# A change to a kernel

A Trainium2 kernel in Tile for eight cores. Each change is traced through the code before it is run; then its result is given, and at the end why.

## The inputs

From the reference program:

~~~python
kernel_name = 'mk_adaln_d1_jaxref_r8_be4a76'
~~~

The reference program's inputs, by name, type and shape, before any split over the cores:

~~~text
L0_attn_x: bfloat16 [32, 256, 128]
L0_attn_Wg: bfloat16 [128, 128]
L0_attn_bg: bfloat16 [128]
L0_attn_Wv: bfloat16 [128, 128]
L0_attn_bv: bfloat16 [128]
L0_attn_Wd: bfloat16 [128, 128]
L0_attn_bd: bfloat16 [128]
L0_ffn_gate_w: bfloat16 [8, 128]
L0_ffn_gate_b: bfloat16 [8]
L0_ffn_w1: bfloat16 [8, 128, 512]
L0_ffn_b1: bfloat16 [8, 512]
L0_ffn_w2: bfloat16 [8, 512, 128]
L0_ffn_b2: bfloat16 [8, 128]
L0_c: bfloat16 [32, 128]
L0_wmod: bfloat16 [128, 768]
~~~

## The kernel

This version passes the check below.

~~~python
from concourse import mybir
from concourse.libnrt import (PhysicalAddress, get_dma_mask_from_physical,
                              logical_to_physical_core_id)
F32 = mybir.dt.float32
BF = mybir.dt.bfloat16
ALU = mybir.AluOpType
ACT = mybir.ActivationFunctionType
GROUPS = [list(range(8))]
NB = 4
K = 3
def input_shard_spec():
    ax = ("core_a", "core_b", "hbm")
    return {"L0_attn_x": (ax, None, None), "L0_c": (ax, None)}
ORDER = (
    (58, 0), (109, 0), (65, 0), (88, 0), (95, 0), (69, 0), (71, 0), (77, 0), (90, 0), (89, 0), (59, 0), (1,
    0), (0, 0), (8, 0), (3, 0), (111, 0), (2, 0), (105, 0), (9, 0), (64, 0), (103, 0), (4, 0), (84, 0), (11,
    0), (68, 0), (10, 0), (5, 0), (94, 0), (62, 0), (12, 0), (14, 0), (7, 0), (13, 0), (86, 0), (6, 0), (17,
    0), (22, 0), (25, 0), (106, 0), (15, 0), (30, 0), (23, 0), (18, 0), (16, 0), (82, 0), (24, 0), (19, 0),
    (31, 1), (28, 0), (27, 0), (20, 0), (134, 0), (21, 0), (32, 0), (26, 0), (29, 0), (136, 0), (133, 0), (33,
    0), (35, 0), (34, 0), (135, 0), (37, 0), (290, 0), (39, 0), (44, 0), (36, 0), (112, 0), (38, 0), (81, 0),
    (291, 1), (184, 0), (40, 0), (137, 0), (107, 0), (72, 0), (41, 0), (185, 1), (114, 0), (80, 0), (138, 0),
    (76, 0), (100, 0), (96, 0), (85, 0), (92, 0), (42, 0), (43, 0), (45, 0), (139, 0), (75, 0), (46, 0), (61,
    0), (140, 1), (141, 0), (48, 0), (47, 0), (142, 0), (116, 0), (50, 0), (131, 0), (49, 0), (97, 0), (87,
    0), (143, 1), (51, 0), (115, 0), (187, 0), (52, 0), (132, 1), (145, 0), (53, 0), (146, 0), (63, 0), (91,
    0), (83, 0), (108, 0), (55, 0), (149, 1), (110, 0), (78, 0), (99, 0), (60, 0), (101, 0), (67, 0), (54, 0),
    (151, 0), (189, 0), (186, 0), (144, 0), (56, 0), (237, 0), (188, 0), (152, 0), (104, 0), (57, 1), (238,
    0), (190, 0), (239, 0), (147, 0), (292, 0), (241, 0), (296, 0), (150, 0), (148, 0), (294, 0), (293, 0),
    (316, 0), (318, 0), (191, 0), (320, 0), (297, 0), (153, 0), (298, 0), (299, 0), (117, 0), (74, 0), (73,
    0), (66, 0), (295, 0), (118, 0), (154, 0), (317, 0), (119, 0), (155, 0), (156, 0), (321, 1), (121, 0),
    (319, 0), (157, 0), (322, 0), (300, 0), (158, 0), (323, 0), (301, 0), (159, 0), (120, 0), (304, 0), (160,
    0), (165, 0), (161, 0), (306, 0), (122, 0), (124, 0), (310, 0), (162, 0), (308, 0), (123, 0), (70, 0),
    (113, 0), (163, 0), (79, 0), (125, 0), (309, 0), (93, 0), (102, 0), (98, 0), (126, 0), (324, 0), (302, 0),
    (311, 0), (325, 0), (164, 0), (307, 0), (127, 0), (167, 1), (166, 0), (128, 0), (192, 0), (240, 0), (305,
    0), (193, 0), (168, 0), (326, 1), (129, 0), (312, 0), (194, 0), (169, 0), (313, 0), (130, 0), (242, 0),
    (328, 0), (243, 0), (314, 0), (332, 0), (244, 0), (329, 0), (330, 0), (333, 1), (334, 0), (303, 0), (331,
    0), (170, 0), (342, 0), (171, 0), (348, 0), (335, 0), (172, 0), (346, 0), (315, 0), (173, 0), (349, 1),
    (344, 0), (174, 0), (195, 0), (343, 0), (336, 0), (177, 0), (196, 0), (327, 0), (338, 0), (347, 0), (245,
    0), (339, 0), (175, 0), (337, 0), (176, 0), (246, 0), (345, 0), (197, 0), (178, 0), (198, 0), (199, 0),
    (247, 0), (340, 0), (370, 0), (200, 0), (374, 0), (202, 1), (371, 1), (372, 0), (201, 0), (356, 0), (375,
    0), (358, 0), (373, 1), (350, 0), (204, 0), (352, 0), (357, 0), (203, 0), (353, 0), (205, 0), (362, 0),
    (179, 0), (359, 0), (206, 0), (376, 0), (180, 0), (351, 0), (363, 0), (181, 1), (248, 0), (360, 0), (207,
    0), (208, 0), (377, 0), (209, 0), (249, 0), (210, 0), (251, 0), (361, 0), (211, 0), (252, 0), (378, 0),
    (213, 0), (212, 0), (255, 1), (381, 0), (214, 0), (380, 0), (218, 0), (215, 0), (250, 0), (354, 0), (257,
    0), (384, 0), (216, 0), (386, 0), (253, 0), (388, 0), (385, 0), (387, 1), (390, 0), (254, 0), (379, 0),
    (258, 0), (389, 0), (182, 0), (217, 0), (364, 0), (220, 1), (219, 0), (366, 0), (183, 0), (382, 0), (367,
    0), (391, 0), (341, 0), (365, 0), (256, 0), (221, 0), (368, 1), (392, 0), (222, 0), (394, 0), (259, 0),
    (420, 0), (355, 0), (393, 0), (421, 0), (261, 0), (406, 0), (260, 0), (408, 0), (407, 0), (412, 0), (409,
    1), (223, 0), (369, 0), (410, 0), (413, 0), (262, 0), (224, 0), (263, 0), (422, 0), (411, 0), (265, 0),
    (426, 0), (225, 0), (264, 0), (395, 0), (427, 0), (383, 0), (266, 0), (414, 0), (267, 0), (268, 0), (226,
    0), (415, 0), (271, 0), (396, 0), (424, 0), (227, 0), (423, 0), (434, 0), (269, 0), (425, 1), (440, 0),
    (436, 0), (441, 0), (438, 0), (230, 0), (270, 0), (228, 0), (416, 0), (273, 0), (229, 0), (439, 0), (428,
    0), (231, 0), (429, 0), (272, 0), (232, 0), (431, 0), (435, 0), (397, 0), (233, 0), (274, 0), (417, 0),
    (234, 0), (275, 0), (437, 0), (235, 0), (418, 0), (484, 0), (236, 0), (456, 0), (398, 1), (485, 0), (458,
    0), (457, 1), (460, 0), (459, 0), (462, 0), (399, 1), (470, 0), (461, 1), (472, 0), (471, 0), (488, 0),
    (400, 0), (419, 0), (473, 1), (276, 0), (401, 0), (474, 0), (489, 0), (430, 0), (277, 0), (442, 0), (463,
    0), (279, 0), (443, 0), (278, 0), (432, 0), (444, 0), (280, 0), (445, 0), (475, 0), (283, 0), (281, 0),
    (512, 0), (402, 0), (433, 0), (518, 0), (446, 1), (513, 1), (404, 0), (516, 0), (476, 0), (514, 0), (282,
    0), (403, 0), (519, 1), (490, 0), (517, 0), (447, 0), (464, 0), (465, 0), (284, 0), (477, 0), (405, 0),
    (467, 0), (285, 0), (466, 0), (515, 0), (286, 0), (478, 0), (468, 0), (448, 1), (481, 0), (287, 0), (491,
    0), (479, 0), (288, 0), (449, 1), (480, 0), (289, 0), (486, 0), (482, 0), (498, 0), (487, 0), (450, 0),
    (504, 0), (469, 0), (451, 0), (502, 0), (499, 1), (505, 0), (500, 0), (492, 0), (503, 1), (495, 0), (501,
    0), (494, 0), (483, 0), (493, 0), (506, 0), (452, 0), (496, 0), (507, 0), (509, 0), (454, 0), (508, 0),
    (497, 0), (539, 0), (545, 0), (453, 0), (510, 0), (543, 0), (541, 0), (520, 0), (544, 0), (522, 0), (540,
    1), (455, 0), (542, 0), (521, 0), (546, 1), (511, 0), (523, 0), (553, 0), (557, 0), (524, 0), (555, 0),
    (559, 0), (558, 0), (547, 0), (548, 0), (556, 1), (560, 0), (525, 0), (567, 0), (554, 0), (569, 0), (568,
    1), (570, 0), (573, 0), (561, 0), (550, 0), (574, 0), (562, 0), (549, 0), (571, 0), (537, 0), (526, 1),
    (572, 0), (564, 0), (563, 0), (527, 1), (538, 0), (575, 0), (576, 0), (552, 0), (551, 0), (530, 0), (528,
    0), (577, 0), (566, 1), (578, 0), (531, 0), (532, 0), (565, 0), (580, 1), (529, 0), (533, 0), (579, 0),
    (581, 0), (582, 0), (583, 0), (534, 0), (535, 0), (584, 0), (536, 0), (586, 0), (585, 0), (587, 0),
)
class Planner:
    OUT = {"PE": 200, "ACT": 190, "DVE": 180, "Pool": 110, "SP": 650, "DMA": 300, "LINK": 110}
    def __init__(self):
        self.ops, self.tags, self.ext = [], {}, {}
        self.due, self.step, self.after = 0, 1, 0
    def tag(self, name, bufs):
        self.tags[name] = bufs
    def ready(self, key, t):
        self.ext[key] = t
    def phase(self, due, step=1, after=0):
        self.due, self.step, self.after = due, step, after
    def op(self, options, reads=(), writes=(), alloc=()):
        self.ops.append(dict(opt=options, r=list(reads), w=list(writes), al=list(alloc),
                             p=self.due, nb=self.after, i=len(self.ops)))
        self.due += self.step
    def plan(self):
        ops = self.ops
        last_w, readers, users = {}, {}, {}
        slot_seq = {t: [] for t in self.tags}
        for o in ops:
            o["deps"] = set()
            for k in o["r"]:
                if k in last_w:
                    o["deps"].add(last_w[k])
            for k in o["w"]:
                if k in last_w:
                    o["deps"].add(last_w[k])
                o["deps"].update(readers.get(k, ()))
            for k in o["r"]:
                readers.setdefault(k, []).append(o["i"])
            for k in o["w"]:
                last_w[k], readers[k] = o["i"], []
            o["deps"].discard(o["i"])
            for k in set(o["r"]) | set(o["w"]):
                users.setdefault(k, set()).add(o["i"])
        end, eng_of, free, order, todo = {}, {}, {}, [], list(ops)
        def slot_ready(o):
            t = 0
            for tag, key in o["al"]:
                seq = slot_seq[tag]
                n = len(seq) - self.tags[tag]
                if n >= 0:
                    for u in users[seq[n]]:
                        if u not in end:
                            return None
                        t = max(t, end[u] + 100)
            return t
        while todo:
            cands = []
            for o in todo:
                if any(d not in end for d in o["deps"]):
                    continue
                s = slot_ready(o)
                if s is None:
                    continue
                base = max([s, o["nb"]] + [self.ext.get(k, 0) for k in o["r"]])
                pick = None
                for (e, d, fn) in o["opt"]:
                    d0 = d
                    rd = base
                    for q in o["deps"]:
                        lat = self.OUT[eng_of[q]]
                        if eng_of[q] == e and e in ("PE", "SP"):
                            lat = 0
                        rd = max(rd, end[q] + lat)
                    st = max(rd, free.get(e, 0))
                    if e == "PE":
                        d = d * (0.833 if st < 15500 else 0.53) + 10 + (60 if rd > free.get(e, 0) else 0)
                    if pick is None or st + d < pick[0]:
                        pick = (st + d, st, e, (o["i"], o["opt"].index((e, d0, fn))))
                cands.append((pick[1], o["p"], o, pick))
            assert cands, "planner stuck: " + str([(o["w"], o["al"]) for o in todo[:8]])
            best = None
            for e in {c[3][2] for c in cands}:
                mine = [c for c in cands if c[3][2] == e]
                t0 = min(c[0] for c in mine)
                c = min((c for c in mine if c[0] <= t0 + 40), key=lambda c: c[1])
                if best is None or (c[0], c[1]) < (best[0], best[1]):
                    best = c
            st, _, o, (en, _, e, fn) = best
            end[o["i"]], eng_of[o["i"]], free[e] = en, e, en
            for tag, key in o["al"]:
                slot_seq[tag].append(key)
            order.append((st, len(order), fn, e, en, o["w"]))
            todo.remove(o)
        order.sort(key=lambda q: (q[0], q[1]))
        self.order = order
        return [q[2] for q in order]
def kernel(tc, ins, outs):
    nc = tc.nc
    with (
        tc.sbuf_pool(name="const", bufs=1) as cp,
        tc.sbuf_pool(name="hid", bufs=1) as hp,
        tc.sbuf_pool(name="prod", bufs=1) as pp,
        tc.psum_pool(name="ps", bufs=6) as pf,
        tc.psum_pool(name="ps_y", bufs=2) as py,
    ):
        every = cp.tile([128, 2, 8, 256], BF, name="every")
        near = [cp.tile([128, 3, 256], BF, name=f"near{i}") for i in range(2)]
        far = [cp.tile([128, 4, 256], BF, name=f"far{i}") for i in range(2)]
        mine = cp.tile([128, NB, 256], BF, name="mine")
        for t in near + far:
            nc.vector.memset(t[:], 0.0)
        with tc.collective(replica_groups=GROUPS, shared_outs=[every[:]] + [t[:] for t in near + far], sems=6) as cc:
            body(tc, nc, ins, outs[0], cp, hp, pp, py, pf, every, near, far, mine, cc)
def body(tc, nc, ins, out, cp, hp, pp, py, pf, every, near, far, mine, cc):
    P = Planner()
    P.tag("ps", 6)
    P.tag("y", 2)
    T = {}
    def sb(key, shape, dt=F32):
        T[key] = cp.tile(shape, dt, name=key)
        return T[key]
    def fe_tile(key, shape, dt=F32):
        T[key] = pf.tile(shape, dt, name=key, tag="ps")
        return T[key]
    V, G, A, PE = nc.vector, nc.gpsimd, nc.scalar, nc.tensor
    x = ins["L0_attn_x"]
    xr = x.rearrange("b (p j) d -> p b j d", j=2)
    xall = sb("xall", [128, NB, 2, 128], BF)
    crow = sb("crow", [4, 128], BF)
    rowa = sb("rowa", [3, 128], BF)
    rowb = sb("rowb", [40, 128], BF)
    wmod = sb("wmod", [128, 768], BF)
    W = sb("W", [128, 3, 128], BF)
    w1 = sb("w1", [128, 8, 512], BF)
    w2 = sb("w2", [128, 32, 128], BF)
    b2 = sb("b2", [16, 2, 128], BF)
    gbias = sb("gbias", [1, 8], BF)
    ident = sb("ident", [128, 128], BF)
    zero = sb("zero", [128, 128], BF)
    ones = sb("ones", [1, 128], BF)
    mhalf = sb("mhalf", [128, 2])
    dummy = sb("dummy", [1, 2])
    w1d = ins["L0_ffn_w1"].rearrange("e d h -> d e h")
    w2d = ins["L0_ffn_w2"].rearrange("e (c h) o -> h (e c) o", h=128)
    with tc.manual_schedule():
        V.memset(dummy[:], 0.0)
        V.memset(ident[:], 0.0)
        V.memset(zero[:], 0.0)
        V.memset(ones[:], 1.0)
        V.memset(mhalf[:], -0.5)
        V.memset(b2[:], 0.0)
        A.dma_start(out=crow[:], in_=ins["L0_c"][:, :])
        A.activation(dummy[:, 1:2], dummy[:, 0:1], ACT.Tanh)
        G.affine_select(out=ident[:], in_=ident[:], compare_op=ALU.not_equal, fill=1.0, base=0,
                        pattern=[[-1, 128]], channel_multiplier=1)
        sp = nc.sync
        sp.dma_start(out=xall[:, 0], in_=xr[:, 0])
        sp.dma_start(out=wmod[:], in_=ins["L0_wmod"][:, :])
        for i, nm in enumerate(("d", "v", "g")):
            sp.dma_start(out=W[:, i, :], in_=ins[f"L0_attn_W{nm}"][:, :])
        for i, nm in enumerate(("d", "v", "g")):
            sp.dma_start(out=rowa[i:i + 1, :], in_=ins[f"L0_attn_b{nm}"].rearrange("(o d) -> o d", o=1))
        sp.dma_start(out=xall[:, 1], in_=xr[:, 1])
        sp.dma_start(out=rowb[0:32, :], in_=ins["L0_ffn_b1"].rearrange("e (c h) -> (e c) h", h=128))
        sp.dma_start(out=rowb[32:40, :], in_=ins["L0_ffn_gate_w"][:, :])
        sp.dma_start(out=gbias[:], in_=ins["L0_ffn_gate_b"].rearrange("(o e) -> o e", o=1))
        for j in range(2):
            sp.dma_start(out=b2[8 * j:8 * j + 8, j, :], in_=ins["L0_ffn_b2"][:, :])
        for q in range(4):
            sp.dma_start(out=w1[:, 2 * q:2 * q + 2, :], in_=w1d[:, 2 * q:2 * q + 2, :])
            sp.dma_start(out=w2[:, 8 * q:8 * q + 8, :], in_=w2d[:, 8 * q:8 * q + 8, :])
            if q == 0:
                sp.dma_start(out=xall[:, 2:4], in_=xr[:, 2:4])
        for k, t in dict(x0=2300, c=2660, wmod=3400, W0=3600, W1=3950, W2=4350, rowa=5200, x1=5700,
                         rowb=6500, gbias=6700, b2=7100, x2_in=10000, x3=10000).items():
            P.ready(k, t)
        P.ready("zero", 900)
        for e in range(8):
            P.ready(f"w1_{e}", (8200, 10800, 13000, 15200)[e // 2])
            P.ready(f"w2_{e}", (9700, 12300, 14500, 16700)[e // 2])
        def stats(src, skey, nm, extra_nmr):
            st, mv = sb(f"st{nm}", [128, 2, 6]), sb(f"mv{nm}", [128, 2, 2])
            rs, ve, nmr = sb(f"rs{nm}", [128, 2]), sb(f"ve{nm}", [128, 2]), sb(f"nmr{nm}", [128, 2])
            for j in range(2):
                P.op([("DVE", 202, lambda j=j: V.bn_stats(st[:, j, :], src()[:, j, :]))],
                     [skey[j]] + [k for k in ("x2x0",) if nm == "b0"], [f"st{nm}{j}"])
            for j in range(2):
                P.op([("DVE", 75, lambda j=j: V.bn_aggr(mv[:, j, :], st[:, j, :]))], [f"st{nm}{j}"], [f"mv{nm}{j}"])
            P.op([("DVE", 71, lambda: V.tensor_scalar(ve[:], mv[:, :, 1], 1e-5, None, ALU.add))],
                 [f"mv{nm}0", f"mv{nm}1"], [f"ve{nm}"])
            P.op([("Pool", 664, lambda: G.tensor_tensor(rs[:], ve[:], mhalf[:], ALU.pow))], [f"ve{nm}"], [f"rs{nm}"])
            if extra_nmr:
                P.op([("DVE", 75, lambda: V.scalar_tensor_tensor(nmr[:], mv[:, :, 0], -1.0, rs[:], ALU.mult, ALU.mult))],
                     [f"rs{nm}", f"mv{nm}0", f"mv{nm}1"], [f"nmr{nm}"])
            return mv, rs, nmr
        def normalize(src, skey, dst, dkey, nm, mv, rs, nmr, fast, dve_ns):
            for j in range(2):
                if fast:
                    P.op([("DVE", dve_ns, lambda j=j: V.tensor_scalar(
                        dst[:, j, :], src()[:, j, :], mv[:, j, 0:1], rs[:, j:j + 1], ALU.subtract, ALU.mult))],
                        [skey, f"rs{nm}", f"mv{nm}{j}"], [f"{dkey}{j}"])
                else:
                    P.op([("Pool", 420, lambda j=j: G.tensor_scalar(
                        dst[:, j, :], src()[:, j, :], rs[:, j:j + 1], nmr[:, j:j + 1], ALU.mult, ALU.add)),
                          ("DVE", dve_ns, lambda j=j: V.tensor_scalar(
                        dst[:, j, :], src()[:, j, :], rs[:, j:j + 1], nmr[:, j:j + 1], ALU.mult, ALU.add))],
                        [skey, f"nmr{nm}"], [f"{dkey}{j}"])
        def ln1(b):
            xn = sb(f"xn{b}", [128, 2, 128], BF)
            xk = {0: "x0", 1: "x1", 2: "x2_in", 3: "x3"}[b]
            src = lambda: xall[:, b]
            mv, rs, nmr = stats(src, [xk, xk], f"a{b}", b > 0)
            normalize(src, xk, xn, f"xn{b}_", f"a{b}", mv, rs, nmr, b == 0, 223)
        def setup_mod():
            cTf = {}
            th, sl = sb("th", [128, 4]), sb("sl", [128, 4])
            shl = sb("shl", [128, 2, 4], BF)
            ctb = sb("ctb", [128, 4])
            def ct():
                t = fe_tile("cT", [128, 4], BF)
                PE.transpose(t[:], crow[:], ident[0:4, 0:4])
            P.op([("PE", 30, ct)], ["c"], ["cT"], [("ps", "cT")])
            P.op([("ACT", 100, lambda: A.activation(th[:], T["cT"][:], ACT.Tanh, scale=0.5))], ["cT"], ["th"])
            P.op([("DVE", 75, lambda: V.scalar_tensor_tensor(shl[:, 0], th[:], 1.0, T["cT"][:], ALU.add, ALU.mult))],
                 ["th", "cT"], ["shi"])
            P.op([("DVE", 75, lambda: V.scalar_tensor_tensor(sl[:], th[:], 1.0, T["cT"][:], ALU.add, ALU.mult))],
                 ["th", "cT"], ["sl"])
            P.op([("DVE", 73, lambda: V.tensor_tensor(shl[:, 1], sl[:], shl[:, 0], ALU.subtract))],
                 ["sl", "shi"], ["slo"])
            def mm(ks, key):
                t = fe_tile(key, [128, len(ks), 4])
                for n, k in enumerate(ks):
                    for i in range(2):
                        PE.matmul(t[:, n, :], lhsT=wmod[:, k * 128:(k + 1) * 128], rhs=shl[:, i],
                                  start=(i == 0), stop=(i == 1))
            P.op([("PE", 140, lambda: mm((1, 0), "modA"))], ["shi", "slo", "wmod"], ["modA"], [("ps", "modA")])
            P.op([("PE", 260, lambda: mm((4, 3, 2, 5), "modB"))], ["shi", "slo", "wmod"], ["modB"], [("ps", "modB")])
            sc1, sh1 = sb("sc1", [128, 4]), sb("sh1", [128, 4])
            sc2, sh2 = sb("sc2", [128, 4]), sb("sh2", [128, 4])
            P.op([("DVE", 71, lambda: V.tensor_scalar(sc1[:], T["modA"][:, 0, :], 0.5, 1.0, ALU.mult, ALU.add))],
                 ["modA"], ["sc1"])
            P.op([("DVE", 71, lambda: V.tensor_scalar(sh1[:], T["modA"][:, 1, :], 0.5, None, ALU.mult))],
                 ["modA"], ["sh1"])
        def warm(n):
            for i in range(n):
                def mm(i=i):
                    if i == 0:
                        T["warm"] = py.tile([128, 4, 128], F32, name="warm", tag="y")
                    PE.matmul(T["warm"][:, 0, :], lhsT=zero[:], rhs=zero[:], start=True, stop=True)
                t = 1800 + i * 110 if i < 30 else 5100 + (i - 30) * 270
                P.phase(t, 0, t)
                P.op([("PE", 128, mm)], ["zero"] + (["warm0"] if i else []), [f"warm{i}"], [("y", "warm0")] if i == 0 else [])
        def setup_w():
            wT = sb("wT", [128, 3, 128], BF)
            def tr():
                t = fe_tile("wTp", [128, 3, 128], BF)
                for i in range(3):
                    PE.transpose(t[:, i, :], W[:, i, :], ident[:])
            P.op([("PE", 384, tr)], ["W0", "W1", "W2"], ["wTp"], [("ps", "wTp")])
            P.op([("ACT", 371, lambda: A.copy(wT[:], T["wTp"][:]))], ["wTp"], ["wT"])
            bh = sb("bh", [128, 3])
            bvc = sb("bvc", [128, 1])
            def tb():
                t = fe_tile("rT", [128, 4], BF)
                PE.transpose(t[:, 0:3], rowa[:], ident[0:3, 0:3])
            P.op([("PE", 128, tb)], ["rowa"], ["rT"], [("ps", "rT")])
            P.op([("DVE", 70, lambda: V.tensor_scalar(bh[:], T["rT"][:, 0:3], 0.5, None, ALU.mult))], ["rT"], ["bh"])
            P.op([("DVE", 70, lambda: V.tensor_copy(bvc[:], T["rT"][:, 1:2]))], ["rT"], ["bvc"])
        def setup_mod2():
            sc2, sh2 = T["sc2"], T["sh2"]
            ta, tb = sb("ta", [128, 2, 4]), sb("tb", [128, 2, 4])
            hgab, hgl = sb("hgab", [128, 2, 4]), sb("hgl", [128, 2, 4], BF)
            mB = lambda: T["modB"][:, 2:4, :]
            P.op([("DVE", 73, lambda: V.tensor_scalar(tb[:], mB(), 0.0, 0.5, ALU.is_ge, ALU.subtract))], ["modB"], ["tb"])
            P.op([("DVE", 73, lambda: V.tensor_tensor(ta[:], tb[:], mB(), ALU.mult))], ["modB", "tb"], ["ta"])
            P.op([("DVE", 73, lambda: V.scalar_tensor_tensor(hgab[:], ta[:], 0.25, tb[:], ALU.max, ALU.mult))],
                 ["ta", "tb"], ["hgab"])
            P.op([("DVE", 71, lambda: V.tensor_scalar(sc2[:], T["modB"][:, 0, :], 0.5, 1.0, ALU.mult, ALU.add))],
                 ["modB"], ["sc2"])
            P.op([("DVE", 71, lambda: V.tensor_scalar(sh2[:], T["modB"][:, 1, :], 0.5, None, ALU.mult))],
                 ["modB"], ["sh2"])
            sga = sb("sga", [128, 4])
            P.op([("DVE", 71, lambda: V.tensor_scalar(sga[:], hgab[:, 0], -0.5, None, ALU.mult))], ["hgab"], ["sga"])
            P.op([("DVE", 71, lambda: V.tensor_copy(hgl[:, 0], hgab[:, 1]))], ["hgab"], ["hgl0"])
            P.op([("DVE", 71, lambda: V.tensor_tensor(hgl[:, 1], hgab[:, 1], hgl[:, 0], ALU.subtract))],
                 ["hgab", "hgl0"], ["hgl"])
        def setup_late():
            b1c, gwT = sb("b1c", [128, 32]), sb("gwT", [128, 8], BF)
            def tr():
                t = fe_tile("rbT", [128, 40], BF)
                PE.transpose(t[:], rowb[:], ident[0:40, 0:40])
            P.op([("PE", 128, tr)], ["rowb"], ["rbT"], [("ps", "rbT")])
            P.op([("DVE", 98, lambda: V.tensor_copy(b1c[:], T["rbT"][:, 0:32]))], ["rbT"], ["b1c"])
            P.op([("DVE", 70, lambda: V.tensor_copy(gwT[:], T["rbT"][:, 32:40]))], ["rbT"], ["gwT"])
        h2 = sb("h2", [128, NB * 2, 128], BF)
        g = sb("g", [128, NB * 2, 8])
        acc = sb("acc", [128, NB * 2, 128])
        x2 = sb("x2", [128, NB * 2, 128])
        gbB = sb("gbB", [128, NB, 128])
        def fe(b):
            cs = slice(2 * b, 2 * b + 2)
            sc1, sh1, sc2, sh2 = (T[k] for k in ("sc1", "sh1", "sc2", "sh2"))
            wT, bh, bvc, sga = T["wT"], T["bh"], T["bvc"], T["sga"]
            h1 = sb(f"h1{b}", [128, 2, 128], BF)
            tha, av = (sb(f"{n}{b}", [128, 256]) for n in ("tha", "av"))
            vb = sb(f"vb{b}", [128, 2, 128])
            uu, ss = (sb(f"{n}{b}", [128, 256]) for n in ("uu", "ss"))
            thg, sgg = (sb(f"{n}{b}", [128, 2, 128]) for n in ("thg", "sgg"))
            yy, xn2 = (sb(f"{n}{b}", [128, 2, 128], BF) for n in ("yy", "xn2"))
            xn = T[f"xn{b}"]
            tim = lambda ap: ap.rearrange("d (p j) -> d p j", j=2)
            chk = lambda ap: ap.rearrange("d j p -> d p j")
            def tr():
                t = fe_tile(f"xT{b}", [128, 2, 128], BF)
                for j in range(2):
                    PE.transpose(t[:, j, :], xn[:, j, :], ident[:])
            P.op([("PE", 256, tr)], [f"xn{b}_0", f"xn{b}_1"], [f"xT{b}"], [("ps", f"xT{b}")])
            P.op([("DVE", 319, lambda: V.tensor_scalar(h1[:], T[f"xT{b}"][:], sc1[:, b:b + 1], sh1[:, b:b + 1],
                                                       ALU.mult, ALU.add)),
                  ("ACT", 452, lambda: A.activation(h1[:], T[f"xT{b}"][:], ACT.Identity, bias=sh1[:, b:b + 1],
                                                    scale=sc1[:, b:b + 1]))],
                 [f"xT{b}", "sc1", "sh1"], [f"h1{b}"])
            def mmz(i, key, n, k):
                if k == 0:
                    fe_tile(key, [128, n, 2, 128])
                PE.matmul(T[key][:, k], lhsT=wT[:, i, :], rhs=h1[:], start=True, stop=True)
            if b == 0:
                zs = [(f"z{q}{b}", f"z{q}{b}", 1, 0) for q in "dvg"]
            else:
                zs = [(f"zd{b}", f"zd{b}", 1, 0), (f"zvg{b}", f"zvg{b}", 2, 0), (f"zvg{b}", f"zvg{b}b", 2, 1)]
            for i, (tk, key, n, k) in enumerate(zs):
                P.op([("PE", 256, lambda i=i, tk=tk, n=n, k=k: mmz(i, tk, n, k))],
                     [f"h1{b}", "wT"] + ([tk] if k else []), [key], [("ps", tk)] if k == 0 else [])
            zv = lambda: T[zs[1][0]][:, zs[1][3]]
            zg = lambda: T[zs[2][0]][:, zs[2][3]]
            kv, kg = zs[1][1], zs[2][1]
            vdep = [kv, kg] if b else [kv]
            P.op([("ACT", 358, lambda: A.activation(tim(tha[:]), chk(T[f"zd{b}"][:, 0]), ACT.Tanh, bias=bh[:, 0:1], scale=0.5))],
                 [f"zd{b}", "bh"], [f"tha{b}"])
            P.op([("Pool", 363, lambda: G.tensor_scalar(av[:], tha[:], 0.5, 0.5, ALU.mult, ALU.add))],
                 [f"tha{b}"], [f"av{b}"])
            vbo = [("DVE", 335, lambda: V.tensor_scalar(vb[:], zv(), bvc[:], None, ALU.add))]
            if b:
                vbo.append(("ACT", 358, lambda: A.activation(vb[:], zv(), ACT.Identity, bias=bvc[:])))
            P.op(vbo, vdep + ["bvc"], [f"vb{b}"])
            P.op([("DVE", 335, lambda: V.scalar_tensor_tensor(tim(uu[:]), tim(tha[:]), 1.0, chk(vb[:]),
                                                              ALU.subtract, ALU.mult))],
                 [f"vb{b}", f"tha{b}"], [f"uu{b}"])
            P.op([("ACT", 358, lambda: A.activation(thg[:], zg(), ACT.Tanh, bias=bh[:, 2:3], scale=0.5))],
                 [kg, "bh"] + ([f"vb{b}", kv] if b else []), [f"thg{b}"])
            P.op([("Pool", 527, lambda: G.tensor_scalar(sgg[:], thg[:], sga[:, b:b + 1], sga[:, b:b + 1], ALU.mult, ALU.add))],
                 [f"thg{b}", "sga"], [f"sgg{b}"])
            P.op([("DVE", 582, lambda: V.tensor_tensor_scan(ss[:], av[:], uu[:], 0.0, ALU.mult, ALU.add))],
                 [f"av{b}", f"uu{b}"], [f"ss{b}"])
            for j in range(2):
                P.op([("DVE", 202, lambda j=j: V.tensor_tensor(yy[:, j, :], sgg[:, j, :], tim(ss[:])[:, :, j], ALU.mult))],
                     [f"sgg{b}", f"ss{b}"], [f"yy{b}{j}"])
            def mx():
                PE.matmul(T[f"x2p{b}"][:], lhsT=ident[:], rhs=xall[:, b], start=True, stop=False)
            def my(j):
                PE.matmul(T[f"x2p{b}"][:, j, :], lhsT=yy[:, j, :], rhs=ident[:], start=False, stop=(j == 1))
            def mx2(j):
                if j == 0:
                    fe_tile(f"x2p{b}", [128, 2, 128])
                if b and j == 0:
                    mx()
                my(j)
            def mxx():
                fe_tile(f"x2p{b}", [128, 2, 128])
                mx()
            if b == 0:
                P.op([("PE", 256, mxx)], ["x0", "zg0"], ["x2x0"], [("ps", "x2x0")])
                for j in range(2):
                    P.op([("PE", 128, lambda j=j: my(j))], [f"yy{b}{j}", "x2x0"] + ([f"x2p{b}0"] if j else []), [f"x2p{b}{j}"])
            else:
                for j in range(2):
                    P.op([("PE", 128 if j else 384, lambda j=j: mx2(j))], [f"yy{b}{j}"] + ([f"x2p{b}0"] if j else []),
                         [f"x2p{b}{j}"], [("ps", f"x2p{b}0")] if j == 0 else [])
            src = lambda: T[f"x2p{b}"]
            mv, rs, nmr = stats(src, [f"x2p{b}1", f"x2p{b}1"], f"b{b}", b > 0)
            P.op([("ACT", 264, lambda: A.copy(x2[:, cs, :], T[f"x2p{b}"][:]))], [f"x2p{b}0", f"x2p{b}1", f"stb{b}0", f"stb{b}1"] + (["x2x0"] if b == 0 else []), [f"x2{b}"])
            if b == 0:
                normalize(src, "x2x0", xn2, f"xn2{b}_", f"b{b}", mv, rs, nmr, True, 319)
            else:
                normalize(lambda: x2[:, cs, :], f"x2{b}", xn2, f"xn2{b}_", f"b{b}", mv, rs, nmr, False, 256)
            def tr2():
                t = fe_tile(f"x2T{b}", [128, 2, 128], BF)
                for j in range(2):
                    PE.transpose(t[:, j, :], xn2[:, j, :], ident[:])
            P.op([("PE", 256, tr2)], [f"xn2{b}_0", f"xn2{b}_1"], [f"x2T{b}"], [("ps", f"x2T{b}")])
            P.op([("DVE", 319, lambda: V.tensor_scalar(h2[:, cs, :], T[f"x2T{b}"][:], sc2[:, b:b + 1], sh2[:, b:b + 1],
                                                       ALU.mult, ALU.add)),
                  ("ACT", 452, lambda: A.activation(h2[:, cs, :], T[f"x2T{b}"][:], ACT.Identity, bias=sh2[:, b:b + 1],
                                                    scale=sc2[:, b:b + 1]))],
                 [f"x2T{b}", "sc2", "sh2"], [f"h2{b}"])
        def gates(b):
            cs = slice(2 * b, 2 * b + 2)
            gwT = T["gwT"]
            mx, dl, mk, ex, em = (sb(f"{n}{b}", [128, 2, 8]) for n in ("mx", "dl", "mk", "ex", "em"))
            sm, ri = sb(f"sm{b}", [128, 2]), sb(f"ri{b}", [128, 2])
            def mm():
                t = fe_tile(f"lg{b}", [128, 2, 8])
                for j in range(2):
                    PE.matmul(t[:, j, :], lhsT=h2[:, 2 * b + j, :], rhs=gwT[:], start=True, stop=False)
                    PE.matmul(t[:, j, :], lhsT=ones[:], rhs=gbias[:], start=False, stop=True)
            P.op([("PE", 300, mm)], [f"h2{b}", "gwT", "gbias"], [f"lg{b}"], [("ps", f"lg{b}")])
            lg = lambda: T[f"lg{b}"]
            P.op([("DVE", 146, lambda: [V.max(mx[:, j, :], lg()[:, j, :]) for j in range(2)])], [f"lg{b}"], [f"mx{b}"])
            P.op([("DVE", 85, lambda: V.tensor_tensor(dl[:], lg()[:], mx[:, :, 0:1].to_broadcast([128, 2, 8]), ALU.subtract))],
                 [f"lg{b}", f"mx{b}"], [f"dl{b}"])
            P.op([("DVE", 85, lambda: V.tensor_tensor(mk[:], lg()[:], mx[:, :, 1:2].to_broadcast([128, 2, 8]), ALU.is_ge))],
                 [f"lg{b}", f"mx{b}"], [f"mk{b}"])
            P.op([("ACT", 107, lambda: A.activation(ex[:], dl[:], ACT.Exp))], [f"dl{b}"], [f"ex{b}"])
            P.op([("DVE", 85, lambda: V.tensor_reduce(sm[:], ex[:], mybir.AxisListType.X, ALU.add))], [f"ex{b}"], [f"sm{b}"])
            P.op([("DVE", 81, lambda: V.reciprocal(ri[:], sm[:]))], [f"sm{b}"], [f"ri{b}"])
            P.op([("Pool", 176, lambda: G.tensor_tensor(em[:], ex[:], mk[:], ALU.mult))], [f"ex{b}", f"mk{b}"], [f"em{b}"])
            P.op([("DVE", 85, lambda: V.scalar_tensor_tensor(
                g[:, cs, :], em[:], 2.0, ri[:].unsqueeze(2).to_broadcast([128, 2, 8]), ALU.mult, ALU.mult))],
                [f"em{b}", f"ri{b}"], [f"g{b}"])
        def gb_rows(b):
            hgl = T["hgl"]
            def mm():
                t = fe_tile(f"gbp{b}", [128, 128])
                for k in range(2):
                    PE.matmul(t[:], lhsT=hgl[:, k, b:b + 1].to_broadcast([128, 128]), rhs=ident[:],
                              start=(k == 0), stop=(k == 1))
            P.op([("PE", 256, mm)], ["hgl"], [f"gbp{b}"], [("ps", f"gbp{b}")])
            P.op([("DVE", 198, lambda: V.tensor_copy(gbB[:, b, :], T[f"gbp{b}"][:])),
                  ("ACT", 200, lambda: A.copy(gbB[:, b, :], T[f"gbp{b}"][:]))], [f"gbp{b}"], [f"gbB{b}"])
        def b2_term(b):
            cs = slice(2 * b, 2 * b + 2)
            gbf, gT = sb(f"gbf{b}", [128, 2, 8], BF), sb(f"gT{b}", [16, 128], BF)
            P.op([("DVE", 77, lambda: V.tensor_copy(gbf[:], g[:, cs, :]))], [f"g{b}"], [f"gbf{b}"])
            def tr():
                t = fe_tile(f"gTp{b}", [16, 128], BF)
                PE.transpose(t[:], gbf[:].rearrange("p j e -> p (j e)"), ident[:])
            P.op([("PE", 128, tr)], [f"gbf{b}"], [f"gTp{b}"], [("ps", f"gTp{b}")])
            P.op([("ACT", 158, lambda: A.copy(gT[:], T[f"gTp{b}"][:])),
                  ("DVE", 198, lambda: V.tensor_copy(gT[:], T[f"gTp{b}"][:]))], [f"gTp{b}"], [f"gT{b}"])
            def mm():
                t = fe_tile(f"b2p{b}", [128, 2, 128])
                for j in range(2):
                    PE.matmul(t[:, j, :], lhsT=gT[:], rhs=b2[:, j, :], start=True, stop=True)
            P.op([("PE", 256, mm)], [f"gT{b}", "b2"], [f"b2p{b}"], [("ps", f"b2p{b}")])
            P.op([("ACT", 264, lambda: A.copy(acc[:, cs, :], T[f"b2p{b}"][:])),
                  ("DVE", 335, lambda: V.tensor_copy(acc[:, cs, :], T[f"b2p{b}"][:]))], [f"b2p{b}"], [f"acc{b}"])
        def expert(e, b0, nb, mode="acc"):
            n = nb * 256
            cs = slice(2 * b0, 2 * (b0 + nb))
            bs = range(b0, b0 + nb)
            u = f"{b0}_{e}"
            b1c = T["b1c"]
            for c in range(4):
                k = e * 4 + c
                def l1(c=c):
                    if c == 0:
                        T[f"hid{u}"] = hp.tile([128, 4, n], BF, name=f"hid{u}")
                    t = T[f"zp{u}_{c}"] = pf.tile([128, 512], F32, name=f"zp{u}_{c}", tag="ps")
                    PE.matmul(t[:, 0:n], lhsT=w1[:, e, c * 128:(c + 1) * 128],
                              rhs=h2[:, cs, :].rearrange("d j p -> d (j p)"), start=True, stop=True)
                al = [("ps", f"zp{u}_{c}")]
                P.op([("PE", n, l1)], [f"h2{b}" for b in bs] + [f"w1_{e}"] + ([f"hid{u}"] if c else []),
                     [f"zp{u}_{c}"] + ([f"hid{u}"] if c == 0 else []), al)
                P.op([("ACT", 571 if nb == 2 else 358, lambda c=c, k=k: A.activation(
                    T[f"hid{u}"][:, c, 0:n], T[f"zp{u}_{c}"][:, 0:n], ACT.Relu, bias=b1c[:, k:k + 1])),
                    ("DVE", 658 if nb == 2 else 392, lambda c=c, k=k: V.tensor_scalar(
                        T[f"hid{u}"][:, c, 0:n], T[f"zp{u}_{c}"][:, 0:n], b1c[:, k:k + 1], 0.0, ALU.add, ALU.max))],
                    [f"zp{u}_{c}", "b1c", f"hid{u}"], [f"hid{u}_{c}"])
            for j in range(2 * nb):
                def l2(j=j):
                    if j == 0:
                        T[f"yp{u}"] = py.tile([128, 4, 128], F32, name=f"yp{u}", tag="y")
                    for c in range(4):
                        PE.matmul(T[f"yp{u}"][:, j, :], lhsT=T[f"hid{u}"][:, c, j * 128:(j + 1) * 128],
                                  rhs=w2[:, 4 * e + c, :], start=(c == 0), stop=(c == 3))
                P.op([("PE", 512, l2)], [f"hid{u}_{c}" for c in range(4)] + [f"w2_{e}", f"hid{u}"] + ([f"yp{u}"] if j else []),
                     [f"yp{u}" if j == 0 else f"yp{u}_{j}"], [("y", f"yp{u}")] if j == 0 else [])
            ykeys = [f"yp{u}"] + [f"yp{u}_{j}" for j in range(1, 2 * nb)]
            if mode == "acc":
                def mulg():
                    t = T[f"pr{u}"] = pp.tile([128, 2 * nb, 128], F32, name=f"pr{u}")
                    V.tensor_tensor(t[:, 0:2 * nb], T[f"yp{u}"][:, 0:2 * nb],
                                    g[:, cs, e:e + 1].to_broadcast([128, 2 * nb, 128]), ALU.mult)
                def mulga():
                    t = T[f"pr{u}"] = pp.tile([128, 2 * nb, 128], F32, name=f"pr{u}")
                    for j in range(2 * nb):
                        A.activation(t[:, j, :], T[f"yp{u}"][:, j, :], ACT.Copy, scale=g[:, 2 * b0 + j, e:e + 1])
                P.op([("DVE", 602 if nb == 2 else 335, mulg), ("ACT", 505 * nb, mulga)], ykeys + [f"g{b}" for b in bs], [f"pr{u}"])
                P.op([("Pool", 1217 if nb == 2 else 679, lambda: G.tensor_tensor(
                    acc[:, cs, :], acc[:, cs, :], T[f"pr{u}"][:, 0:2 * nb], ALU.add))],
                    [f"pr{u}"] + [f"acc{b}" for b in bs], [f"acc{b}" for b in bs])
            else:
                b = b0
                for j in range(2):
                    P.op([("DVE", 260, lambda j=j: V.scalar_tensor_tensor(
                        T[f"tl{u}"][:, j, :], T[f"yp{u}"][:, j, :], g[:, 2 * b + j, e:e + 1], gbB[:, b, :],
                        ALU.mult, ALU.mult))],
                        [ykeys[j], ykeys[0], f"g{b}", f"gbB{b}"], [f"tl{u}{j}"])
        od = out.rearrange("(r b) (p j) d -> b p r j d", r=8, j=2)
        def p2p(b):
            sems = cc.sems[b:b + 2] if b == 2 else cc.sems[b + 1:b + 3]
            n, f = near[b - 2], far[b - 2]
            for arm in tc.SwitchCoreId([mybir.EngineType.Pool], n=128):
                rank = arm.logical % 8
                phys = [logical_to_physical_core_id(arm.logical - rank + r, arm.node_id_4, trn_type="TRN2")
                        for r in range(8)]
                if rank:
                    pa = PhysicalAddress.from_phys(phys[0], node_id=arm.node_id_4)
                    cc.remote_dma(n[:, rank - 1, :] if rank < 4 else f[:, rank - 4, :], mine[:, b, :],
                                  remote_sem=sems[rank // 4], pid=pa.pnc, routing_id=pa.rid,
                                  dma_engine_mask=get_dma_mask_from_physical(phys[rank], phys[0]))
                else:
                    cc.wait_entry_barrier(synchronizes=[n[:], f[:]])
                    for sem, lo, hi, t in ((sems[0], 1, 4, n), (sems[1], 4, 8, f)):
                        cc.wait_inc(sem, sum(bin(get_dma_mask_from_physical(phys[r], phys[0])).count("1")
                                             for r in range(lo, hi)), acquire=[t[:]])
        def out_part(b, q, eng):
            r0, r1 = ((1, 4), (4, 8))[q]
            t = (near, far)[q][b - 2]
            eng.dma_start(out=od[b][:, r0:r1].rearrange("p r j d -> p r (j d)"), in_=t[:])
        def own_part(b, eng):
            eng.dma_start(out=od[b][:, 0].rearrange("p j d -> p (j d)"), in_=mine[:, b, :])
        def send(b):
            if b == 2:
                P.op([("SP", 400, lambda: own_part(b, nc.sync))], [f"mine{b}"], [f"outo{b}"])
                P.op([("DMA", 200, None)], [f"outo{b}"], [f"outp{b}"])
                P.op([("Pool", 350, lambda: p2p(b))], [f"mine{b}"], [f"tx{b}"])
                P.op([("DMA", 300, None)], [f"tx{b}"], [f"in{b}0"])
                P.op([("LINK", 1600, None)], [f"tx{b}"], [f"in{b}1"])
                for q in range(2):
                    P.op([("SP", 400, lambda q=q: out_part(b, q, nc.sync))], [f"in{b}{q}"], [f"outi{b}{q}"])
                    P.op([("DMA", (600, 800)[q], None)], [f"outi{b}{q}"], [f"out{b}{q}"])
                return
            def tx():
                cc.remote_dma_broadcast_einops(every[:, b], mine[:, b, :], remote_sem=cc.sems[b],
                                               repeat="R p f -> S p R f")
                cc.wait_inc(cc.sems[b], 16, acquire=[every[:, b]])
            P.op([("Pool", 100, tx)], [f"mine{b}"], [f"tx{b}"])
            P.op([("DMA", 1500, None)], [f"tx{b}"], [f"every{b}"])
            for q in range(2):
                P.op([("SP", 400, lambda q=q: nc.sync.dma_start(
                    out=od[b][:, 4 * q:4 * q + 4].rearrange("p r j d -> p r (j d)"),
                    in_=every[:, b, 4 * q:4 * q + 4, :]))], [f"every{b}"], [f"outi{b}{q}"])
                P.op([("DMA", 800, None)], [f"outi{b}{q}"], [f"out{b}{q}"])
        def send_last():
            b = NB - 1
            own_part(b, nc.scalar)
            p2p(b)
            out_part(b, 0, nc.sync)
            out_part(b, 1, nc.scalar)
        def finish(b):
            cs = slice(2 * b, 2 * b + 2)
            t = sb(f"fin{b}", [128, 2, 128])
            P.op([("DVE", 335, lambda: V.tensor_tensor(t[:], acc[:, cs, :], gbB[:, b, :].unsqueeze(1).to_broadcast([128, 2, 128]), ALU.mult)),
                  ("Pool", 679, lambda: G.tensor_tensor(t[:], acc[:, cs, :], gbB[:, b, :].unsqueeze(1).to_broadcast([128, 2, 128]), ALU.mult))],
                 [f"acc{b}", f"gbB{b}"], [f"fin{b}"])
            m = lambda: mine[:, b, :].rearrange("p (j o) -> p j o", j=2)
            P.op([("DVE", 335, lambda: V.tensor_tensor(m(), t[:], x2[:, cs, :], ALU.add)),
                  ("Pool", 679, lambda: G.tensor_tensor(m(), t[:], x2[:, cs, :], ALU.add))],
                 [f"fin{b}", f"x2{b}"], [f"mine{b}"])
            send(b)
        def finish_last(b, early, late):
            cs = slice(2 * b, 2 * b + 2)
            for e in early:
                P.phase(P.due + 1000, 0)
                expert(e, b, 1)
            t, base = sb(f"fin{b}", [128, 2, 128]), sb(f"base{b}", [128, 2, 128])
            P.op([("DVE", 335, lambda: V.tensor_tensor(t[:], acc[:, cs, :], gbB[:, b, :].unsqueeze(1).to_broadcast([128, 2, 128]), ALU.mult))],
                 [f"acc{b}", f"gbB{b}"], [f"fin{b}"])
            P.op([("DVE", 335, lambda: V.tensor_tensor(base[:], t[:], x2[:, cs, :], ALU.add))],
                 [f"fin{b}", f"x2{b}"], [f"base{b}0", f"base{b}1"])
            for i, e in enumerate(late):
                u = f"{b}_{e}"
                sb(f"tl{u}", [128, 2, 128])
                P.phase(P.due + 1000, 0)
                expert(e, b, 1, mode="late")
                fin = i == len(late) - 1
                for j in range(2):
                    def add(j=j, u=u, fin=fin):
                        dst = mine[:, b, j * 128:(j + 1) * 128] if fin else base[:, j, :]
                        V.tensor_tensor(dst, T[f"tl{u}"][:, j, :], base[:, j, :], ALU.add)
                    def addp(j=j, u=u, fin=fin):
                        dst = mine[:, b, j * 128:(j + 1) * 128] if fin else base[:, j, :]
                        G.tensor_tensor(dst, T[f"tl{u}"][:, j, :], base[:, j, :], ALU.add)
                    P.op([("DVE", 202, add), ("Pool", 410, addp)], [f"tl{u}{j}", f"base{b}{j}"],
                         [f"mine{b}" if j == 0 else f"mine{b}_1"] if fin else [f"base{b}{j}"])
        t0 = 14000
        one, two = 1250, 2250
        need = [t0, t0 + K * one]
        need.append(need[1] + (8 - K) * two)
        need.append(need[2] + K * two)
        P.phase(0)
        ln1(0)
        setup_mod()
        setup_w()
        setup_mod2()
        fe(0)
        warm(56)
        P.phase(7000)
        setup_late()
        for b in range(NB):
            n = need[b]
            if b:
                P.phase(n - 11500, 100, n - 16000)
                ln1(b)
                P.phase(n - 10000, 400, n - 14000)
                fe(b)
            P.phase(n + 500, 100)
            gates(b)
            P.phase(n + 2500, 100)
            b2_term(b)
            P.phase(8500 + 100 * b, 0, 5500)
            gb_rows(b)
        t = t0
        for e in range(K):
            P.phase(t, 0)
            expert(e, 0, 1)
            t += one
        for e in range(K, 8):
            P.phase(t, 0)
            expert(e, 0, 2)
            t += two
        P.phase(t + 3000)
        finish(0)
        for e in range(K):
            P.phase(t, 0)
            expert(e, 1, 2)
            t += two
        P.phase(t + 3000)
        finish(1)
        for e in range(K, 8):
            P.phase(t, 0)
            expert(e, 2, 2)
            t += two
        P.phase(t)
        finish(2)
        P.phase(t, 50)
        finish_last(3, range(K - 3), range(K - 3, K))
        P.op([("Pool", 250, None)], ["mine3", "mine3_1", "tx0", "tx1", "tx2"], ["txl"])
        P.op([("DMA", 300, None)], ["txl"], ["in30"])
        P.op([("LINK", 1600, None)], ["txl"], ["in31"])
        P.op([("SP", 400, None)], ["in30"], ["outi30"])
        P.op([("DMA", 600, None)], ["outi30"], ["out30"])
        P.op([("SP", 400, None)], ["in31"], ["outi31"])
        P.op([("DMA", 800, None)], ["outi31", "out30", "outp2"] + [f"out{b}{q}" for b in range(3) for q in range(2)], ["end"])
        for i, k in ORDER or P.plan():
            fn = P.ops[i]["opt"][k][2]
            if fn is not None:
                fn()
    send_last()
~~~

## The check

Each version is built for the chip and then run in the instruction-level simulator with its race detector on. The run must end, and the outputs must be finite and agree with the reference within bounds. A version can fail by a data race, a semaphore race, a deadlock, NaN or inf, wrong values, a read of memory that it has not written, or a refusal by the build. The simulator fills memory that was never written with NaN and refuses most reads of bytes that still belong to an earlier tile. Tile gives a tile its slot at its first write; tiles of one tag take their slots in the order in which the code first writes them, while other ready work may be reordered; a deadlock over slots is found when the kernel is built. The race detector takes semaphore waits and drains, with what follows from them, as order. Queue order serves between TensorE's matmuls and transposes, except in the row-tile case below; on another engine it does not order a compute instruction's write after an earlier compute instruction's read, whatever the distance. It also counts as data races, when nothing orders them, two engines on one PSUM bank and 32-partition quadrant, reads included; two matmuls from different row tiles of one tiling mode into one bank and quadrant; and two Pool instructions in which different Q7 cores both read or both write the same 16 partitions, the cores being counted from each operand's start partition. A wait on an engine's compute instruction covers its earlier compute instructions. Most reads of SBUF or PSUM bytes last written under another tensor's name are refused, padding included.

## Change 1, to the kernel above

~~~diff
--- before.py
+++ after.py
@@ -169,11 +169,8 @@
         near = [cp.tile([128, 3, 256], BF, name=f"near{i}") for i in range(2)]
         far = [cp.tile([128, 4, 256], BF, name=f"far{i}") for i in range(2)]
         mine = cp.tile([128, NB, 256], BF, name="mine")
-        for t in near + far:
-            nc.vector.memset(t[:], 0.0)
-        with tc.collective(replica_groups=GROUPS, shared_outs=[every[:]] + [t[:] for t in near + far], sems=6) as cc:
-            body(tc, nc, ins, outs[0], cp, hp, pp, py, pf, every, near, far, mine, cc)
-def body(tc, nc, ins, out, cp, hp, pp, py, pf, every, near, far, mine, cc):
+        body(tc, nc, ins, outs[0], cp, hp, pp, py, pf, every, near, far, mine)
+def body(tc, nc, ins, out, cp, hp, pp, py, pf, every, near, far, mine):
     P = Planner()
     P.tag("ps", 6)
     P.tag("y", 2)
@@ -215,6 +212,8 @@
         A.activation(dummy[:, 1:2], dummy[:, 0:1], ACT.Tanh)
         G.affine_select(out=ident[:], in_=ident[:], compare_op=ALU.not_equal, fill=1.0, base=0,
                         pattern=[[-1, 128]], channel_multiplier=1)
+        for t in near + far:
+            G.memset(t[:].bitcast(F32), 0.0)
         sp = nc.sync
         sp.dma_start(out=xall[:, 0], in_=xr[:, 0])
         sp.dma_start(out=wmod[:], in_=ins["L0_wmod"][:, :])
@@ -233,6 +232,10 @@
             sp.dma_start(out=w2[:, 8 * q:8 * q + 8, :], in_=w2d[:, 8 * q:8 * q + 8, :])
             if q == 0:
                 sp.dma_start(out=xall[:, 2:4], in_=xr[:, 2:4])
+    with (
+        tc.collective(replica_groups=GROUPS, shared_outs=[every[:]] + [t[:] for t in near + far], sems=6) as cc,
+    ):
+      with tc.manual_schedule():
         for k, t in dict(x0=2300, c=2660, wmod=3400, W0=3600, W1=3950, W2=4350, rowa=5200, x1=5700,
                          rowb=6500, gbias=6700, b2=7100, x2_in=10000, x3=10000).items():
             P.ready(k, t)
@@ -709,4 +712,4 @@
             fn = P.ops[i]["opt"][k][2]
             if fn is not None:
                 fn()
-    send_last()
+      send_last()
~~~

### Trace

1. The hunks, in order.
 - Hunk 1 (`kernel`): removes `nc.vector.memset(t[:], 0.0)` over near0, near1, far0, far1, and the `with tc.collective(...)` around `body`. The parameter `cc` goes.
 - Hunk 2 (first `tc.manual_schedule()` block): adds `G.memset(t[:].bitcast(F32), 0.0)` for the same four tiles, after `affine_select` and before the SP loads.
 - Hunk 3: closes that block after the loads, opens `tc.collective` with the same groups, `shared_outs` and `sems=6`, then a second `tc.manual_schedule()`.
 - Hunk 4: `send_last()` moves from 4 to 6 spaces.
 - No PSUM bank, pool tag, planner key or loop bound is altered.

2. Python structure. The `with (` stands at 4 spaces and its body at 6: `with tc.manual_schedule():` at 6, its body at 8. The unchanged lines from `for k, t in dict(...)` on already stand at 8. `send_last()` at 6 is therefore inside the collective and outside the manual block, as it was before. `cc` was a parameter and is now bound by `as cc` in `body`. Its readers are the closures `p2p` and `tx`, defined and called below the binding, so no unbound name results.

3. Shapes and legality of the new memset. near0 is [128, 3, 256] bf16, 1536 bytes per partition; as fp32 it is [128, 3, 128]. far0 is [128, 4, 256], 2048 bytes, as fp32 [128, 4, 128]. Both inner rows are 512 bytes, so the reinterpretation divides evenly. Could the start be off a 4-byte boundary? Tile pads SBUF slots to 32-byte units, so the start is aligned. The destination is SBUF and the engine GpSimd, for which the Trainium skill lists memset as a common operation; PSUM is not involved. Fp32 zero is the bit pattern of two bf16 zeros, so the later bf16 readers see 0.0. Every byte of the four tiles is covered, as before.

4. Name under which bytes are written. Does a bitcast view make the later read of `t[:]` one of another tensor's bytes? The view is of the same tile, under the same name and the same address range. `out_part` reads `near[b-2]` or `far[b-2]` through `t[:]`, which falls within the bytes written.

5. Neighbours on Pool. Before the memsets stands `affine_select` on `ident`; after them comes the collective's entry, and later the planned Pool work. The memsets write four disjoint tiles, each from partition 0 over 128 partitions. Q7 core k serves partitions 16k to 16k+15 in each one, so no two different cores write the same 16 partitions. `ident` has other bytes. `affine_select` still depends on `V.memset(ident[:], 0.0)` through Tile's tracking, since both name `ident[:]`.

6. What the removed Vector memsets ordered. They were the first writes of near and far, and preceded `tc.collective`, whose `shared_outs` lists the tiles. The new ones also precede it in the traced order: block one in full, then the collective. The hazard would be a remote write by rank 1 into `near0[:, 0, :]` on rank 0, landing before or during rank 0's memset. Rank 0's readiness is announced on entry with `shared_outs=[every[:]] + [t[:] for t in near + far]`, which names the tiles the memsets write. Entry comes after the memset in the trace, so Tile has the write to order against. What the entry emits inside is not printed; the announced tiles and their relative order are the same, only the writer's engine differs.

7. Readers on ranks 1 to 7. They never receive into near or far and read the zeros in `out_part(2, 0)`, `out_part(2, 1)` and in `send_last`. The writer is now Pool and the reader an SP or ACT DMA; that is an ordinary RAW dependency on the tile, and Tile emits its wait across the block boundary. On rank 0, `cc.wait_inc(..., acquire=[t[:]])` covers the arrivals.

8. Does the block boundary break anything else? Block one writes `xall`, `wmod`, `W`, `rowa`, `rowb`, `w1`, `w2`, `b2`, `gbias`, `ident`, `zero`, `ones`, `mhalf`, `dummy` and `crow`; block two reads them. The `cp` pool stays open around both, and each tile has its own name, so with `bufs=1` no slot is reused. For example `b2[8:16, 1, :]` is memset by Vector and then loaded by SP, both in block one, and read by `mm` in block two.

9. Could the late entry deadlock? Entry depends on the memsets, which depend on nothing, and perhaps on queue positions behind `affine_select`, which waits for one Vector memset. The SP and ACT loads wait only on local work. No instruction of block one waits for a peer, so all eight cores reach entry. First peer-dependent work is `send(0)`, after entry on every core.

10. Semaphores. `sems=6`: blocks 0 and 1 use `cc.sems[0]` and `[1]`; b=2 uses `cc.sems[2:4]`; b=3 uses `cc.sems[4:6]`. No overlap and no count changed. `wait_inc(cc.sems[b], 16)` is untouched.

11. Planner order. ORDER indexes `P.ops`, and no `P.op` call is added or dropped; indices such as (58, 0) still name the same ops. `P.ready` only feeds `plan()`, which ORDER replaces. Slot order of tags "ps" and "y" is therefore the same as before.

12. `every`. It was never memset in either version; it is filled by the broadcast and acquired by `wait_inc`, before `od[b]` is written from it. No uncovered read appears.

13. Weighing. No certain fault was met. The riskiest new access is the Pool memset of near and far against remote writes from peers; it is closed by the collective opening after it with those tiles in `shared_outs`, together with `wait_entry_barrier(synchronizes=[n[:], f[:]])`. What remains open is how the builder takes a collective opened between two manual blocks, though instructions before the collective were already present in the passing form. The forecast is a pass.

Verdict before the run: it passes the check (chance of passing: 84 in 100).

### Result

The version passed the check.

## Why change 1 passed

A near version failed with a data race:

~~~text
concourse.bass_interp.WorkerRaceCondition: Worker process crashed during simulation: 1 (exit code 1)
Worker 1 raised bass_rust.RaceCondition: Multi-core race on near0_110: prior op issued by core 0, current op issued by core 2 (detected on core 0)
WRITE(near0_110) without proper synchronization with prior op WRITE(near0_110) which is core 0 Pool instruction #7, but this WRITE is only synchronized with core 0 Pool instructions through #4.
Prior Instruction I-146 :  PL Memset wait:S[DMAHOSTGEN0_88]>=16 out=[dt.float32@near0_110_set:[[384, 128], [1, 384]]] mode=Const constant=0  layer=timed_kernel
[cut]
~~~

From that version to this one:

~~~diff
--- before.py
+++ after.py
@@ -170,7 +170,6 @@
         far = [cp.tile([128, 4, 256], BF, name=f"far{i}") for i in range(2)]
         mine = cp.tile([128, NB, 256], BF, name="mine")
-        with tc.collective(replica_groups=GROUPS, shared_outs=[every[:]] + [t[:] for t in near + far], sems=6) as cc:
-            body(tc, nc, ins, outs[0], cp, hp, pp, py, pf, every, near, far, mine, cc)
-def body(tc, nc, ins, out, cp, hp, pp, py, pf, every, near, far, mine, cc):
+        body(tc, nc, ins, outs[0], cp, hp, pp, py, pf, every, near, far, mine)
+def body(tc, nc, ins, out, cp, hp, pp, py, pf, every, near, far, mine):
     P = Planner()
     P.tag("ps", 6)
@@ -215,5 +214,5 @@
                         pattern=[[-1, 128]], channel_multiplier=1)
         for t in near + far:
-            G.memset(t[:].bitcast(F32) if hasattr(t[:], "bitcast") else t[:], 0.0)
+            G.memset(t[:].bitcast(F32), 0.0)
         sp = nc.sync
         sp.dma_start(out=xall[:, 0], in_=xr[:, 0])
@@ -234,4 +233,8 @@
             if q == 0:
                 sp.dma_start(out=xall[:, 2:4], in_=xr[:, 2:4])
+    with (
+        tc.collective(replica_groups=GROUPS, shared_outs=[every[:]] + [t[:] for t in near + far], sems=6) as cc,
+    ):
+      with tc.manual_schedule():
         for k, t in dict(x0=2300, c=2660, wmod=3400, W0=3600, W1=3950, W2=4350, rowa=5200, x1=5700,
                          rowb=6500, gbias=6700, b2=7100, x2_in=10000, x3=10000).items():
@@ -710,3 +713,3 @@
             if fn is not None:
                 fn()
-    send_last()
+      send_last()
~~~

The place most likely to break is the first remote write into rank 0's `near` and `far`. For b=2 rank 2 sends to `n[:, rank - 1, :]`, which is `near0[:, 1, :]` on rank 0, and rank 0 itself clears that tile. Here a peer may write only after rank 0's entry to the collective has told it that the tile is ready, so a local write of the tile that is to come before the peer's, such as this clearing, must precede that entry.

Here the four `G.memset(t[:].bitcast(F32), 0.0)` stand in the first manual block, and `tc.collective(...)` opens only after that block, so the memsets come before the entry.

The near version had the same memsets at the same place inside the manual block, but `kernel` opened `tc.collective` around `body`, so they came after entry. The message shows this: core 2's write to `near0_110` is synchronized with core 0 Pool instructions "through #4", while the memset I-146 is Pool instruction #7. So nothing that core 2's write had behind it, entry included, covered core 0's Pool work beyond #4.

`cc.wait_entry_barrier(synchronizes=[n[:], f[:]])` stood in both versions and did not prevent the race. In the passing kernel the memsets were on Vector, before the collective opened in `kernel`. The deciding rule comes from the message and the code. A chip run was not made.

The trace in hindsight. The forecast was right. Step 6 decided it: the entry comes after the memsets in the traced order, and `shared_outs` names those tiles. Recounted, near0 is 384 and far0 512 fp32 elements per partition; the message's 384 agrees.

No step that the verdict rests on is false. Step 8 slips in a detail: `dummy` is used only in block one, and block two does not read it. Step 13 credits the close partly to `wait_entry_barrier`, which also stood in the near version that raced; that call is not enough by itself, and the opening of `tc.collective` after the memsets is what makes the difference between the two runs. No run without the call is shown.

The result settles step 13's doubt over a collective opened between two manual blocks. Step 6 rested on entry code that is not printed, and its hazard is the one that the near run reports, with core 2 in place of rank 1.

To carry over. When a local memset of a tile that peers write remotely is moved, check that it still precedes the opening of the collective whose `shared_outs` names the tile.
